# A change to a kernel

A Trainium2 kernel in Tile. Each change is traced through the code before it is run; then its result is given, and at the end why.

## The inputs

From the reference program:

~~~python
kernel_name = 'mk_adj_preln_d2_adj_128_2a0b0d'
def setup_inputs(seed: int = 0):
    np.random.seed(seed)
    _w = jnp.asarray
    def _rec_inputs():
        import jax
        import jax.numpy as jnp
        _gk = jax.random.key(seed)
        x = -0.000929 + 1 * jax.random.normal(jax.random.fold_in(_gk, 1), (3327, 128), jnp.float32)
        _w = (1.0 + jnp.arange(3327, dtype=jnp.float32)) ** -0.5
        _w = _w / _w.mean()
        _pij = jnp.clip(0.00240457 * _w[:, None] * _w[None, :], 0.0, 1.0)
        _a = jax.random.uniform(jax.random.fold_in(_gk, 2), (3327, 3327)) < _pij
        _af = _a.astype(jnp.float32)
        adj = _af
        return x, adj
    x, adj = _rec_inputs()
    def _L0_gnn_setup():
        import jax, jax.numpy as jnp
        import numpy as np
        N, C_IN, C_OUT = (8192, 128, 128)
        BN_EPS = 1e-05
        EDGE_PROB = 0.004
        key = jax.random.key(seed)
        k1, k2, k3, k4, k5, k6 = jax.random.split(key, 6)
        node_features = jax.random.normal(k1, (N, C_IN), dtype=jnp.float32)
        adjacency_matrix = (jax.random.uniform(k2, (N, N)) < EDGE_PROB).astype(jnp.float32)
        s = 1.0 / np.sqrt(C_IN)
        W_n = jax.random.uniform(k3, (C_OUT, C_IN), jnp.float32, -s, s)
        b_n = jax.random.uniform(k4, (C_OUT,), jnp.float32, -s, s)
        W_c = jax.random.uniform(k5, (C_OUT, C_IN), jnp.float32, -s, s)
        b_c = jax.random.uniform(k6, (C_OUT,), jnp.float32, -s, s)
        gamma = jnp.ones((C_OUT,), jnp.float32)
        beta = jnp.zeros((C_OUT,), jnp.float32)
        return {'node_features': node_features, 'adjacency_matrix': adjacency_matrix, 'W_n': W_n, 'b_n': b_n, 'W_c': W_c, 'b_c': b_c, 'gamma': gamma, 'beta': beta}
    _L0_gnn_all = _L0_gnn_setup()
    _L0_gnn_in = {k: v for k, v in _L0_gnn_all.items() if k in ('W_n', 'b_n', 'W_c', 'b_c', 'gamma', 'beta', )}
    del _L0_gnn_all
    def _L1_gnn_setup():
        import jax, jax.numpy as jnp
        import numpy as np
        N = 1024
        D = 128
        H = 8
        key = jax.random.key(seed)
        ks = jax.random.split(key, 7)
        s = (D * H) ** (-0.5)
        return {'x': jax.random.normal(ks[0], (N, D), dtype=jnp.float32), 'spatial_encoding': jax.random.normal(ks[1], (N, N), dtype=jnp.float32), 'edge_encoding': jax.random.normal(ks[2], (N, N), dtype=jnp.float32), 'Wq': jax.random.normal(ks[3], (D * H, D), dtype=jnp.float32) * s, 'Wk': jax.random.normal(ks[4], (D * H, D), dtype=jnp.float32) * s, 'Wv': jax.random.normal(ks[5], (D * H, D), dtype=jnp.float32) * s, 'Wo': jax.random.normal(ks[6], (D, D * H), dtype=jnp.float32) * s}
    _L1_gnn_all = _L1_gnn_setup()
    _L1_gnn_in = {k: v for k, v in _L1_gnn_all.items() if k in ('Wq', 'Wk', 'Wv', 'Wo', )}
    del _L1_gnn_all
    return {
        "x": x,
        "adj": adj,
        "L0_gnn_W_n": _L0_gnn_in["W_n"],
        "L0_gnn_b_n": _L0_gnn_in["b_n"],
        "L0_gnn_W_c": _L0_gnn_in["W_c"],
        "L0_gnn_b_c": _L0_gnn_in["b_c"],
        "L0_gnn_gamma": _L0_gnn_in["gamma"],
        "L0_gnn_beta": _L0_gnn_in["beta"],
        "L1_gnn_Wq": _L1_gnn_in["Wq"],
        "L1_gnn_Wk": _L1_gnn_in["Wk"],
        "L1_gnn_Wv": _L1_gnn_in["Wv"],
        "L1_gnn_Wo": _L1_gnn_in["Wo"],
    }
~~~

## The kernel

This version passes the check below. Parts that the changes do not touch are left out, as marked.

~~~python
import math
from contextlib import ExitStack
import concourse.bass as bass
import concourse.tile as tile
from concourse import bass_isa, mybir
from concourse.masks import make_identity
from concourse._compat import with_exitstack
F32 = mybir.dt.float32
F32R = mybir.dt.float32r
I32 = mybir.dt.int32
AF = mybir.ActivationFunctionType
ALU = mybir.AluOpType
AX = mybir.AxisListType
PSUM = bass.MemoryType.PSUM
DRAM = bass.MemoryType.DRAM
N = 3327
D = 128
H = 8
P = 128
NC = 26
T = N * D
NP = NC * P
NB = 512
G = 4
EPS = 1e-5
HALF = 0.5 / math.sqrt(D)
SAFE = 30.0
SU = NC // 2
WC = 19
CH = 4 * NP // D
NG = D // G
EARLY = 3
def pieces(r):
    return [(p0, p1) for p0, p1 in ((0, r // 16 * 16), (r // 16 * 16, r)) if p1 > p0]
# ... lines 35 to 52 left out
):
# ... lines 54 to 58 left out
    blocks = [(n0, min(NB, N - n0)) for n0 in range(0, N, NB)]
    const = ctx.enter_context(tc.tile_pool(name="const", bufs=1))
    dram = ctx.enter_context(tc.tile_pool(name="dram", bufs=1, space=DRAM))
    TP = T + P
    qT = dram.tile([2 * H, TP], F32, name="qT")
    kT = dram.tile([2 * H, TP], F32, name="kT")
    sT = dram.tile([1, T + H], F32, name="sT")
    v1 = dram.tile([TP, H + 1], F32, name="v1")
    att = dram.tile([TP, H], F32, name="att")
    wd = dram.tile([NC - WC, P, N], F32, name="wd")
    xd = dram.tile([NP, D], F32, name="xd")
    hd = dram.tile([P, NP], F32, name="hd")
# ... lines 71 to 74 left out
    ident = const.tile([P, P], F32, name="ident")
    make_identity(nc, ident)
    ones = const.tile([P, P], F32, name="ones")
    nc.vector.memset(ones, 1.0)
    eps = const.tile([P, 1], F32, name="eps")
    nc.vector.memset(eps, EPS)
    wqk = [const.tile([P, H * D], F32, name=n) for n in ("wq", "wk", "wv")]
    wo = const.tile([P, H, D], F32, name="wo")
    amax = const.tile([P, NC], F32, name="amax")
    norm = const.tile([1, 4], F32, name="norm")
    flag = const.tile([1, 1], I32, name="flag")
    low = const.tile([P, 1], F32, name="low")
    LAG = 2
    PRE = 2
    FROM = 4
    qkp = ctx.enter_context(tc.tile_pool(name="qk", bufs=1))
    ksp = ctx.enter_context(tc.tile_pool(name="ks", bufs=1))
    def tile_set(x):
        q = qkp.tile([P, NP], F32R, name=f"q{x}")
        k = qkp.tile([P, NC, P], F32R, name=f"k{x}")
        v = qkp.tile([P, G, NC, H + 1], F32, name=f"v{x}")
        nc.vector.memset(v[96:, :, NC - 1, :], 0.0)
        return q, k, v
    sets = [tile_set(x) for x in range(2)]
    def q_loads(q, p0, d):
        qs = qT[:, bass.ds(d * N, NP)].rearrange("(a h) n -> a h n", h=H)
        return [(q[p0 + i * H : p0 + (i + 1) * H].bitcast(F32), qs[i // 2]) for i in range(4)]
    def k_loads(k, p0, d, n0, n):
        cols = bass.ds(d * N + n0, n)
        return [
            (k[p0 + i * 2 * H : p0 + (i + 1) * 2 * H].bitcast(F32), kT[:, cols])
            for i in range(2)
        ]
    def loads(tiles, d, alone=False):
        q, k, v = tiles
        W = NC * (H + 1)
        vd = v1b[bass.ds(d, G), :]
        vs = v.rearrange("p b c h -> p b (c h)")
        def dma(*args):
            return lambda: nc.sync.dma_start(*args)
        def batch(b):
            return d + b if b else d
        qs = [
            (lambda a=a: nc.scalar.dma_start(*a)) if alone else dma(*a)
            for b in range(G) for a in q_loads(q, 32 * b, batch(b))
        ]
        vv = [
            dma(vs[p0:p1], vd[:, p0 * W : p1 * W].rearrange("b (p w) -> p b w", w=W))
            for p0, p1 in ((0, 112), (112, P - 1))
        ]
        vv.append(dma(
            vs[P - 1 : P, :, : W - (H + 1)],
            vd[:, (P - 1) * W :].rearrange("b (o w) -> o b w", o=1),
        ))
        todo = []
        for half in range(2):
            if alone and half == 0:
                todo += [qs.pop(0) for _ in range(len(qs))]
            ks = ksp.tile([P, NP // 2], F32R, name="ks")
            for b in range(G):
                todo += [
                    dma(*a)
                    for a in k_loads(ks, 32 * b, batch(b), half * (NP // 2), NP // 2)
                ]
            todo += vv if half == 0 else []
            todo += [qs.pop(0) for _ in range(2) if qs]
            for c in range(0, NC, 4):
                n = min(4, NC - c)
                def sort(ks=ks, c=c, n=n, half=half):
                    (nc.vector if alone and c % 8 else nc.gpsimd).tensor_copy(
                        k[:, c : c + n, half * 64 : half * 64 + 64],
                        ks.bitcast(F32).rearrange("g (p c) -> g c p", c=NC)[:, c : c + n, :],
                    )
                todo.append(sort)
                if qs:
                    todo.append(qs.pop(0))
        assert not qs
        return todo
    def projection(wk, hj, j, s, e, quick, ov):
        bank = yield
        nc.tensor.matmul(
            bank[:CH], hj, wqk[s][:, e * NB : (e + 1) * NB], start=True, stop=True
        )
        yield
        tok = slice(j * CH * D, (j + 1) * CH * D)
        if s == 2:
            nc.vector.tensor_copy(
                ov[:CH, e * 64 : (e + 1) * 64, :H],
                bank[:CH].rearrange("p (u h) -> p u h", h=H),
            )
            yield
            if e:
                nc.sync.dma_start(
                    v1[tok, :].rearrange("(p u) h -> p u h", u=D), ov[:CH]
                )
            return
        o = wk.tile([P, 2, NB], F32R, name="o")
        if quick:
            nc.scalar.copy(o[:CH, 0], bank[:CH])
            nc.vector.tensor_sub(o[:CH, 1], bank[:CH], o[:CH, 0].bitcast(F32))
        else:
            f = wk.tile([P, NB], F32, name="pf")
            nc.vector.tensor_copy(f[:CH], bank[:CH])
            nc.gpsimd.tensor_copy(o[:CH, 0], f[:CH])
            nc.gpsimd.tensor_tensor(
                o[:CH, 1], f[:CH], o[:CH, 0].bitcast(F32), ALU.subtract
            )
        yield
        for a in range(2):
            g = a * H + e * (H // 2)
            nc.sync.dma_start(
                (qT, kT)[s][g : g + H // 2, tok].rearrange("g (p u) -> p g u", u=D),
                o[:CH, a].bitcast(F32).rearrange("p (h u) -> p h u", u=D),
            )
    def projections(wk, hj, j, quick, ov):
        return [projection(wk, hj, j, s, e, quick, ov) for s in range(3) for e in range(2)]
    def outputs(wk, j):
        r = min(CH, N - j * CH)
        t = wk.tile([P, H, D], F32, name="t4")
        nc.sync.dma_start(
            t[:CH].rearrange("p e j -> p (e j)"), atr[j * CH : (j + 1) * CH, :]
        )
        xj = wk.tile([P, D], F32, name="xj")
        nc.sync.dma_start(xj[:CH], xd[j * CH : (j + 1) * CH, :])
        tT = wk.tile([P, H, P], F32, name="t4")
        def turn(e):
            bank = yield
            pt = bank.rearrange("p (i q) -> p i q", i=4)
            for i in range(4):
                nc.tensor.transpose(pt[:, i, :CH], t[:CH, 4 * e + i, :], ident[:CH, :CH])
            yield
            nc.vector.tensor_copy(tT[:, 4 * e : 4 * e + 4, :CH], pt[:, :, :CH])
            yield
        def last():
            bank = yield
            for e in range(H):
                nc.tensor.matmul(
                    bank[:CH, :D], tT[:, e, :CH], wo[:, e, :], start=(e == 0), stop=(e == H - 1)
                )
            yield
            y = wk.tile([P, D], F32, name="y")
            nc.vector.tensor_add(y[:CH], bank[:CH, :D], xj[:CH])
            yield
            for p0, p1 in pieces(r):
                nc.sync.dma_start(out[j * CH + p0 : j * CH + p1, :], y[p0:p1])
        return [turn(0), turn(1), last()]
    def drive(part, bank=None):
        if bank is not None:
            next(part)
            part.send(bank)
        else:
            next(part, None)
    with tc.tile_pool(name="l0", bufs=1) as l0, tc.tile_pool(
        name="l0adj", bufs=3
    ) as ap, tc.tile_pool(name="l0s", bufs=2) as sp, tc.tile_pool(
        name="l0p", bufs=1, space=PSUM
    ) as pp:
        xs = l0.tile([P, NC, D], F32, name="xs")
        A = l0.tile([P, NC, D], F32, name="A")
        B = l0.tile([P, NC, P], F32, name="B")
        C = l0.tile([P, NC, P], F32, name="C")
        A2, B2, C2 = (t.rearrange("p c d -> p (c d)") for t in (A, B, C))
        junk = l0.tile([P, N], mybir.dt.bfloat16, name="junk")
        deg = l0.tile([P, NC], F32, name="deg")
        rdeg = l0.tile([P, NC], F32, name="rdeg")
        wn = l0.tile([P, D], F32, name="wn")
        wc = l0.tile([P, D], F32, name="wc")
        cols = l0.tile([P, 4], F32, name="cols")
        bias = l0.tile([P, 1], F32, name="bias")
        acc = [pp.tile([P, NB], F32, name=f"acc{i}") for i in range(len(blocks))]
        aside = pp.tile([P, NB], F32, name="aside")
# ... lines 246 to 249 left out
        for p0, p1 in pieces(N - (NC - 1) * P):
# ... lines 251 to 260 left out
        st = l0.tile([P, NC, 6], F32, name="ln_st")
        mv = l0.tile([P, NC, 2], F32, name="ln_mv")
        sd = l0.tile([P, NC], F32, name="ln_sd")
        rs = l0.tile([P, NC], F32, name="ln_rs")
        mr = l0.tile([P, NC], F32, name="ln_mr")
        def stats(i, root=True):
            cs = range(4 * i, min(NC, 4 * i + 4))
            for c in cs:
                nc.vector.bn_stats(st[:, c, :], xs[:, c, :])
            for c in cs:
                nc.vector.bn_aggr(mv[:, c, :], st[:, c, :])
            if root:
                roots(4 * i, min(NC, 4 * i + 4))
        def roots(c0, c1):
            nc.scalar.activation(sd[:, c0:c1], mv[:, c0:c1, 1], AF.Sqrt, bias=eps)
        def factors(c0, c1):
            nc.vector.reciprocal(rs[:, c0:c1], sd[:, c0:c1])
            nc.vector.scalar_tensor_tensor(
                mr[:, c0:c1], mv[:, c0:c1, 0], -1.0, rs[:, c0:c1], ALU.mult, ALU.mult
            )
        def normalise(i, dst):
            factors(4 * i, min(NC, 4 * i + 4))
            for c in range(4 * i, min(NC, 4 * i + 4)):
                nc.scalar.activation(
                    dst[:, c, :], xs[:, c, :], AF.Relu,
                    bias=mr[:, c : c + 1], scale=rs[:, c : c + 1],
                )
        def turned(i, src, bank):
            n = min(4, NC - 4 * i)
            pt = bank.rearrange("p (i q) -> p i q", i=4)
            for j in range(n):
                nc.tensor.transpose(pt[:, j, :], src[:, 4 * i + j, :], ident)
            return pt[:, :n, :], slice(4 * i, 4 * i + n)
        NQ = (NC + 3) // 4
# ... lines 295 to 300 left out
        def beside(x):
            if x < NQ:
                pt, cs = turned(x, A, aside)
                nc.scalar.copy(B[:, cs, :], pt)
            elif x < 2 * NQ:
                n0 = (x - NQ) * NB
                w = min(NB, NP - n0)
                nc.tensor.matmul(
                    aside[:, :w], wc, B2[:, n0 : n0 + w], start=True, stop=True
                )
                nc.scalar.activation(
                    C2[:, n0 : n0 + w], aside[:, :w], AF.Identity, bias=bias
                )
            elif x < 2 * NQ + 4:
                i = x - 2 * NQ
                sq = sp.tile([P, NB], F32, name="sq")
                w = wqk[i // 2][:, i % 2 * NB : (i % 2 + 1) * NB]
                nc.gpsimd.tensor_tensor(sq, w, w, ALU.mult)
                nc.tensor.matmul(aside[:1, :], ones[:, :1], sq, start=True, stop=True)
                nc.vector.tensor_reduce(norm[:, i : i + 1], aside[:1, :], AX.X, ALU.max)
        def spread(i):
            n = min(4, NC - 4 * i)
            cs = slice(4 * i, 4 * i + n)
            z = sp.tile([P, 4], F32, name="z")
            nc.vector.tensor_scalar(z[:, :n], deg[:, cs], 0.0, None, ALU.is_equal)
            nc.vector.tensor_add(deg[:, cs], deg[:, cs], z[:, :n])
            nc.vector.reciprocal(rdeg[:, cs], deg[:, cs])
            dg = sp.tile([P, 4, P], F32, name="dg")
            for j in range(n):
                nc.gpsimd.tensor_scalar(
                    dg[:, j, :], ident, rdeg[:, 4 * i + j : 4 * i + j + 1], None, ALU.mult
                )
            nc.tensor.matmul(
                aside[:, : n * P], ones, dg[:, :n, :].rearrange("p i q -> p (i q)"),
                start=True, stop=True,
            )
            nc.scalar.copy(B2[:, 4 * i * P : (4 * i + n) * P], aside[:, : n * P])
        for c in range(NC):
            a = ap.tile([P, 7 * NB], F32, name="a")
# ... lines 340 to 353 left out
            i = c - 2 * NQ - 5
            if 0 <= i < NQ - 2 and 4 * i + 4 <= c:
                spread(i)
        spread(NQ - 2)
        weights = []
        for y, (n0, w) in enumerate(blocks[:EARLY]):
            a = ap.tile([P, 7 * NB], F32, name="a")
# ... lines 361 to 363 left out
        def weigh_early():
            a7, n0, w = weights.pop(0)
            nc.scalar.activation(a7[:, :, :w], a7[:, :, :w], AF.Exp, bias=low, scale=2.0)
            nc.sync.dma_start(
                wd[:, :, n0 : n0 + w].rearrange("c p n -> p c n"), a7[:, :, :w]
            )
        top = l0.tile([P, 1], F32, name="top")
        nc.vector.tensor_reduce(top, amax, AX.X, ALU.max)
        nc.tensor.transpose(aside[:1, :P], top, ident)
        b = l0.tile([1, 6], F32, name="bound")
# ... lines 374 to 379 left out
        nc.vector.tensor_scalar(
            b[:, 0:1], b[:, 0:1], (1.001 * D * H * HALF) ** 2, None, ALU.mult
        )
        nc.vector.tensor_reduce(b[:, 1:2], aside[:1, :P], AX.X, ALU.max)
        nc.vector.tensor_scalar(b[:, 2:3], b[:, 1:2], -1.0, SAFE / 2, ALU.mult, ALU.add)
        nc.vector.tensor_tensor(b[:, 3:4], b[:, 2:3], b[:, 2:3], ALU.mult)
        nc.vector.tensor_tensor(b[:, 3:4], b[:, 0:1], b[:, 3:4], ALU.is_le)
        nc.vector.tensor_scalar(b[:, 2:3], b[:, 2:3], 0.0, None, ALU.is_ge)
        nc.vector.tensor_tensor(b[:, 2:3], b[:, 2:3], b[:, 3:4], ALU.mult)
        nc.vector.tensor_scalar(flag, b[:, 2:3], -1.0, 1.0, ALU.mult, ALU.add)
        for i in range(2):
            nc.vector.tensor_scalar(
                b[:, 4 + i : 5 + i], b[:, 2:3], 1e30, -1e30, ALU.mult, ALU.add
            )
        nc.tensor.matmul(aside[:, :2], ones[:1, :P], b[:, 4:6], start=True, stop=True)
        nc.vector.tensor_copy(low, aside[:, :1])
        spread(NQ - 1)
        bst = l0.tile([P, NQ, 6], F32, name="bn_st")
        bmv = l0.tile([P, 2], F32, name="bn_mv")
        scale = l0.tile([P, 1], F32, name="bn_scale")
        shift = l0.tile([P, 1], F32, name="bn_shift")
        nc.vector.memset(A2[:, N:NP], 0.0)
        def hidden(i):
            n0, w = blocks[i]
            s = slice(n0, n0 + w)
            nc.vector.tensor_tensor(A2[:, s], acc[i][:, :w], C2[:, s], ALU.add)
            nc.vector.bn_stats(bst[:, i, :], A2[:, s])
        for i, (n0, w) in enumerate(blocks):
# ... lines 408 to 412 left out
            if i in (3, 6):
# ... lines 414 to 422 left out
        def relu(i):
            n0, w = blocks[i]
            s = slice(n0, n0 + w)
            nc.scalar.activation(A2[:, s], A2[:, s], AF.Relu, bias=shift, scale=scale)
        def residual(i):
            pt, cs = turned(i, A, acc[i])
            nc.vector.tensor_add(xs[:, cs, :], xs[:, cs, :], pt)
            nc.sync.dma_start(
                xd.rearrange("(c p) d -> p c d", p=P)[:, cs, :], xs[:, cs, :]
            )
        def second_norm(i, engine):
            for c in range(4 * i, min(NC, 4 * i + 4)):
                engine.tensor_scalar(
                    C[:, c, :], xs[:, c, :], rs[:, c : c + 1], mr[:, c : c + 1],
                    ALU.mult, ALU.add,
                )
        def columns(i, scalar):
            pt, cs = turned(i, C, acc[i])
            if scalar:
                nc.scalar.activation(B[:, cs, :], pt, AF.Relu)
            else:
                nc.vector.tensor_scalar(B[:, cs, :], pt, 0.0, None, ALU.max)
        def keep_columns(i0, i1):
            s = slice(4 * i0 * P, min(NC, 4 * i1) * P)
            nc.sync.dma_start(hd[:, s], B2[:, s])
        ov0 = l0.tile([P, D, H + 1], F32, name="ov0")
        nc.gpsimd.memset(ov0, 1.0)
        def project_now(j, banks):
            todo = projections(sp, B2[:, j * CH : (j + 1) * CH], j, True, ov0)
            for p, b in zip(todo, banks):
                drive(p, b)
            for p in todo:
                drive(p)
                drive(p)
# ... lines 457 to 468 left out
        residual(2)
        project_now(0, [acc[j] for j in (6, 5, 4, 0)] + [aside, acc[1]])
        first = loads(sets[0], 0, True)
        for start in first:
            start()
        for i in range(4, NQ):
            relu(i)
        for i in range(2, NQ):
# ... lines 477 to 483 left out
        for i in range(1, NQ):
            columns(i, i % 2 == 0)
        keep_columns(0, NQ)
        project_now(1, [acc[j] for j in (0, 1, 2, 3, 4, 5)])
        weigh_early()
    def weigh(tiles, av, w, e, b, c, first, last):
        nc.tensor.matmul(
            av[32 * b : 32 * b + H + 1, :w], tiles[2][:, b, c, :], e,
            start=first, stop=last,
        )
    def finish(rp, av, d0, n0, w):
        avs = rp.tile([P, NB], F32, name="avs")
        nc.vector.tensor_copy(avs[:, :w], av[:, :w])
        yield
        J = 4 if w == NB else 3
        R = w // J
        pt = av.rearrange("p (j q) -> p j q", j=4)
# ... lines 501 to 506 left out
        ri = rp.tile([P, G, 4], F32, name="ri")
        nc.vector.tensor_scalar(ri[:R, :, :J], pv[:R, :, :J, H], 1e-30, None, ALU.max)
        nc.vector.reciprocal(ri[:R, :, :J], ri[:R, :, :J])
        o = rp.tile([P, G, 4, H], F32, name="oq")
# ... lines 511 to 523 left out
    def rows_of(c):
        return min(P, N - c * P)
    with tc.tile_pool(name="zero", bufs=1) as zp:
        z = zp.tile([P, H], F32, name="zeros")
        nc.gpsimd.memset(z, 0.0)
        nc.gpsimd.dma_start(att[T:, :], z)
    def attention():
        with tc.tile_pool(name="adj", bufs=4) as ap, tc.tile_pool(
            name="adw", bufs=3
        ) as wp, tc.tile_pool(name="exd", bufs=3) as ep, tc.tile_pool(
            name="exf", bufs=4
        ) as fp, tc.tile_pool(
            name="res", bufs=2
        ) as rp, tc.tile_pool(name="wk", bufs=2) as wk, tc.tile_pool(
            name="wk1", bufs=1
        ) as wk1, tc.tile_pool(name="psc", bufs=3, space=PSUM) as psc, tc.tile_pool(
            name="pav", bufs=1, space=PSUM
        ) as pav:
            avs2 = [pav.tile([P, NB], F32, name=f"av{x}") for x in range(2)]
            for av in avs2:
                nc.vector.memset(av, 0.0)
            ov = wk1.tile([P, D, H + 1], F32, name="ov")
            nc.gpsimd.memset(ov, 1.0)
            if True:
# ... lines 548 to 551 left out
                def at(i):
                    return i * G
                def pairs(s):
                    last = s == SU - 1
                    plain = [(j // 2, j % 2) for j in range(3 * s, 3 * s + 3 - last)]
                    rest = [(WC + s // 2, 1 - s % 2)]
                    return plain, rest + ([(NC - 1, 0)] if last else [])
# ... lines 559 to 569 left out
                def fetch(x):
                    while wanted and wanted[0][0] <= x:
                        _, kind, i, y, c = wanted.pop(0)
                        n0, w = blocks[y]
                        if kind:
                            a = wp.tile([P, NB], F32, name="wt")
                            nc.sync.dma_start(a[:, :w], wd[c - WC, :, n0 : n0 + w])
                        else:
                            a = ap.tile([P, 2, NB], F32, name="at")
                            n = min(2, WC - 2 * c)
                            nc.sync.dma_start(
                                a[:, :n, :w], adjr[:, 2 * c : 2 * c + n, n0 : n0 + w]
                            )
                        have[kind, i, y, c] = a
                def product(i, y, c, half):
                    q, k, _ = sets[i % 2]
                    n0, w = blocks[y]
                    we = w + w % 2
                    p = psc.tile([P, 2, NB], F32, name="s")
                    for x in range(2):
                        rs = slice(64 * half + 32 * x, 64 * half + 32 * x + 32)
                        nc.tensor.matmul(
                            p[:, x, :we], k[rs, c, :], q[rs, n0 : n0 + we],
                            start=True, stop=True,
                        )
                    return p
                waiting, ending, pending = [], [], []
                late = None
                def more_weights(i, y, s):
                    k, phase = s // 3, s % 3
                    if i or y + 1 >= len(blocks) or y + 1 < EARLY or k > 3:
                        return
                    n0, w = blocks[y + 1]
                    c = WC + 2 * k
                    n = min(2, NC - c)
                    if phase == 0:
                        have["w"] = wk.tile([P, 2, NB], F32, name="t4")
                        nc.sync.dma_start(
                            have["w"][:, :n, :w], adjr[:, c : c + n, n0 : n0 + w]
                        )
                    elif phase == 1:
                        a = have["w"][:, :n, :w]
                        nc.scalar.activation(a, a, AF.Exp, bias=low, scale=2.0)
                    else:
                        nc.sync.dma_start(
                            wd[c - WC : c - WC + n, :, n0 : n0 + w].rearrange("c p n -> p c n"),
                            have["w"][:, :n, :w],
                        )
                def beside(i, y, s):
                    if (y, s) == (0, 3) and i + 2 < NG:
                        j = i + 2
                        hj = wk.tile([P, CH], F32, name="hj")
                        nc.sync.dma_start(hj, hd[:, j * CH : (j + 1) * CH])
                        extra.extend(projections(wk, hj, j, False, ov))
                    if (y, s) == (2, 12) and i:
                        extra.extend(outputs(wk, i - 1))
                    if s in (6, 9) and extra:
                        drive(extra[0], avs2[(i * len(blocks) + y + 1) % 2])
                    if s in (7, 10) and extra:
                        drive(extra[0])
                    if s in (8, 11) and extra:
                        drive(extra.pop(0))
                extra = []
                def second(part):
                    (i, y, s), es = waiting[0]
                    n0, w = blocks[y]
                    av = avs2[(i * len(blocks) + y) % 2]
                    ps = sum(pairs(s), [])
                    for j in (0, 1) if part == 0 else (2, 3):
                        c, half = ps[j]
                        for x in range(2):
                            weigh(
                                sets[i % 2], av, w, es[j][:, x, :w], 2 * half + x, c,
                                s == 0 and part == 0, s == SU - 1 and part == 1,
                            )
                    if part:
                        waiting.pop(0)
                        if s == SU - 1:
                            ending.append(finish(rp, av, at(i), n0, w))
                def step():
                    for g in ending[:1]:
                        if next(g, g) is g:
                            ending.pop(0)
                for x, (i, y, s) in enumerate(steps):
                    n0, w = blocks[y]
                    fetch(x + PRE)
                    k = x - i * SU * len(blocks) - FROM
                    if k == 0 and i + 1 < NG:
                        pending = loads(sets[(i + 1) % 2], at(i + 1))
                        total = len(pending)
                    while pending and (total - len(pending)) * (SU * len(blocks) - FROM - 4) <= k * total:
                        pending.pop(0)()
                    more_weights(i, y, s)
                    due = len(waiting) == LAG
                    plain, rest = pairs(s)
                    d = ep.tile([P, 3, 2, NB], F32, name="d")
                    es = [d[:, j] for j in range(len(plain))]
                    def add(j, p):
                        c = plain[j][0]
                        nc.vector.scalar_tensor_tensor(
                            d[:, j, :, :w], p[:, :, :w], HALF,
                            have[0, i, y, c // 2][:, c % 2, :w]
                            .unsqueeze(1).to_broadcast([P, 2, w]),
                            ALU.mult, ALU.add,
                        )
                    def weighted(c, half):
                        f = fp.tile([P, 2, NB], F32, name="f")
                        p = product(i, y, c, half)
                        nc.scalar.activation(
                            f[:, :, :w], p[:, :, :w], AF.Exp, bias=low, scale=2.0 * HALF
                        )
                        nc.gpsimd.tensor_tensor(
                            f[:, :, :w], f[:, :, :w],
                            have[1, i, y, c][:, :w].unsqueeze(1).to_broadcast([P, 2, w]),
                            ALU.mult,
                        )
                        es.append(f)
# ... lines 687 to 693 left out
                    beside(i, y, s)
                    add(1, product(i, y, *plain[1]))
                    if len(rest) > 1:
                        weighted(*rest[1])
                    else:
                        add(2, product(i, y, *plain[2]))
                    if due:
                        second(1)
                    def late(d=d, w=w, n=len(plain)):
                        flat = d[:, :n].rearrange("p j x n -> p (j x) n")[:, :, :w]
                        nc.scalar.activation(flat, flat, AF.Exp, bias=low, scale=2.0)
                    waiting.append(((i, y, s), es))
                late()
                while waiting:
                    second(0)
                    step()
# ... lines 710 to 716 left out
    def attention_shifted():
        with tc.tile_pool(name="shq", bufs=1) as shp, tc.tile_pool(
            name="adjs", bufs=2
        ) as ap, tc.tile_pool(name="exs", bufs=4) as ep, tc.tile_pool(
            name="ress", bufs=2
        ) as rp, tc.tile_pool(name="pscs", bufs=3, space=PSUM) as psc, tc.tile_pool(
            name="pavs", bufs=1, space=PSUM
        ) as pav:
            avs2 = [pav.tile([P, NB], F32, name=f"avs{x}") for x in range(2)]
# ... lines 726 to 729 left out
            with tc.For_i(0, D, G) as d0:
                for start in loads(tiles, d0):
                    start()
                sh = shp.tile([P, N], F32, name="sh")
# ... lines 734 to 738 left out
                for y, (n0, w) in enumerate(blocks):
# ... lines 740 to 742 left out
                    def retire():
                        c, e = waiting.pop(0)
                        for b in range(G):
                            weigh(tiles, av, w, e[:, b, :w], b, c, c == 0, c == NC - 1)
                    for c in range(NC):
                        if c % 2 == 0:
                            a = ap.tile([P, 2, NB], F32, name="ats")
                            nc.sync.dma_start(a[:, :, :w], adjr[:, c : c + 2, n0 : n0 + w])
                        e = ep.tile([P, G, NB], F32, name="e")
# ... lines 752 to 754 left out
                        for b0 in range(0, G, 2):
                            s = psc.tile([P, 2, NB], F32, name="ss")
# ... lines 757 to 768 left out
                            nc.vector.scalar_tensor_tensor(
                                e[:r, b0 : b0 + 2, :w],
                                s[:r, :, :w],
                                HALF,
# ... lines 773 to 775 left out
                        nc.scalar.activation(e[:r, :, :w], e[:r, :, :w], AF.Exp, scale=2.0)
                        waiting.append((c, e))
                        if len(waiting) > LAG:
                            retire()
                    while waiting:
                        retire()
                    for _ in finish(rp, av, d0, n0, w):
                        pass
    def general():
        with tc.tile_pool(name="gw", bufs=2) as wk, tc.tile_pool(name="gv", bufs=1) as gv, tc.tile_pool(
            name="gp", bufs=1, space=PSUM
        ) as gp:
            banks = [gp.tile([P, NB], F32, name=f"g{i}") for i in range(6)]
            ov = gv.tile([P, D, H + 1], F32, name="gov")
            nc.gpsimd.memset(ov, 1.0)
            for j in range(NG):
                hj = wk.tile([P, CH], F32, name="hj")
                nc.sync.dma_start(hj, hd[:, j * CH : (j + 1) * CH])
                for p, b in zip(projections(wk, hj, j, True, ov), banks):
                    drive(p, b)
                    drive(p)
                    drive(p)
        with tc.tile_pool(name="sh", bufs=1) as sh, tc.tile_pool(
            name="shw", bufs=2
        ) as shw, tc.tile_pool(name="shp", bufs=2, space=PSUM) as shp, tc.tile_pool(
            name="sht", bufs=1, space=PSUM
        ) as sht:
            with tc.For_i(0, D, 1) as d:
                q8 = sh.tile([4 * H, NP], F32R, name="q8")
                k8 = sh.tile([4 * H, NP], F32R, name="k8")
                for args in q_loads(q8, 0, d) + k_loads(k8, 0, d, 0, NP):
                    nc.sync.dma_start(*args)
                big = sh.tile([P, NC, 4], F32, name="big")
                nc.vector.memset(big, 0.0)
                for c in range(NC):
                    r = rows_of(c)
                    a = shw.tile([P, N], F32, name="sa")
                    nc.sync.dma_start(a[:r], adj[c * P : c * P + r, :])
                    for i, m0 in enumerate(range(0, N, 2 * NB)):
                        w = min(2 * NB, N - m0)
                        p = shp.tile([P, 2 * NB], F32, name="sp")
# ... lines 817 to 824 left out
                        nc.vector.scalar_tensor_tensor(
                            a[:r, m0 : m0 + w], p[:r, :w], HALF, a[:r, m0 : m0 + w],
                            ALU.mult, ALU.add,
                        )
                        nc.vector.tensor_reduce(
                            big[:r, c, i : i + 1], a[:r, m0 : m0 + w], AX.X, ALU.max
                        )
                most = sh.tile([P, NC], F32, name="most")
                nc.vector.tensor_reduce(most, big, AX.X, ALU.max)
                pt = sht.tile([NC, P], F32, name="st")
                nc.tensor.transpose(pt, most, ident)
                shift = sh.tile([NC, P], F32, name="shift")
                nc.scalar.mul(shift, pt, -1.0 / HALF)
                nc.sync.dma_start(
                    sT[:, bass.ds(d * N, (NC - 1) * P)].rearrange(
                        "o (c p) -> (o c) p", p=P
# ... lines 841 to 848 left out
        with tc.tile_pool(name="gw2", bufs=2) as wk, tc.tile_pool(
            name="gp2", bufs=1, space=PSUM
        ) as gp:
            banks = [gp.tile([P, NB], F32, name=f"h{i}") for i in range(3)]
# ... lines 853 to 861 left out
def kernel(**inputs):
# ... lines 863 to 867 left out
    def padded(m):
        return np.concatenate([m, np.zeros((NC * P - N, N), m.dtype)])
    def by_h(w):
        return w.reshape(D, H, D).transpose(2, 1, 0).reshape(D, H * D)
# ... lines 872 to 888 left out
    args = [
        nc.dram_tensor(n, v.shape, mybir.dt.from_np(v.dtype), kind="ExternalInput").ap()
        for n, v in arrays.items()
    ]
    out = nc.dram_tensor("out", (N, D), F32, kind="ExternalOutput").ap()
# ... lines 894 to 898 left out
~~~

## The check

Each version is built for the chip and then run in the instruction-level simulator with its race detector on. The run must end, and the outputs must be finite and agree with the reference within bounds. A version can fail by a data race, a semaphore race, a deadlock, NaN or inf, wrong values, a read of memory that it has not written, or a refusal by the build. The simulator fills memory that was never written with NaN and refuses most reads of bytes that still belong to an earlier tile. Tile gives a tile its slot at its first write; tiles of one tag take their slots in the order in which the code first writes them, while other ready work may be reordered; a deadlock over slots is found when the kernel is built.

## Change 1, to the kernel above

~~~diff
--- before.py
+++ after.py
@@ -83,10 +83,11 @@
     amax = const.tile([P, NC], F32, name="amax")
     norm = const.tile([1, 4], F32, name="norm")
     flag = const.tile([1, 1], I32, name="flag")
-    low = const.tile([P, 1], F32, name="low")
-    LAG = 2
+    low_half = const.tile([P, 2], F32, name="low_half")
+    low = low_half[:, 0:1]
+    LAG = 3
     PRE = 2
-    FROM = 4
+    FROM = [3 * SU] + [LAG + 1] * (NG - 1)
     qkp = ctx.enter_context(tc.tile_pool(name="qk", bufs=1))
     ksp = ctx.enter_context(tc.tile_pool(name="ks", bufs=1))
     def tile_set(x):
@@ -105,31 +106,27 @@
             (k[p0 + i * 2 * H : p0 + (i + 1) * 2 * H].bitcast(F32), kT[:, cols])
             for i in range(2)
         ]
-    def loads(tiles, d, alone=False):
-        q, k, v = tiles
+    def v_loads(v, d):
         W = NC * (H + 1)
         vd = v1b[bass.ds(d, G), :]
         vs = v.rearrange("p b c h -> p b (c h)")
+        return [
+            (vs[p0:p1], vd[:, p0 * W : p1 * W].rearrange("b (p w) -> p b w", w=W))
+            for p0, p1 in ((0, 112), (112, P - 1))
+        ] + [(
+            vs[P - 1 : P, :, : W - (H + 1)],
+            vd[:, (P - 1) * W :].rearrange("b (o w) -> o b w", o=1),
+        )]
+    def loads(tiles, d):
+        q, k, v = tiles
         def dma(*args):
             return lambda: nc.sync.dma_start(*args)
         def batch(b):
             return d + b if b else d
-        qs = [
-            (lambda a=a: nc.scalar.dma_start(*a)) if alone else dma(*a)
-            for b in range(G) for a in q_loads(q, 32 * b, batch(b))
-        ]
-        vv = [
-            dma(vs[p0:p1], vd[:, p0 * W : p1 * W].rearrange("b (p w) -> p b w", w=W))
-            for p0, p1 in ((0, 112), (112, P - 1))
-        ]
-        vv.append(dma(
-            vs[P - 1 : P, :, : W - (H + 1)],
-            vd[:, (P - 1) * W :].rearrange("b (o w) -> o b w", o=1),
-        ))
+        qs = [dma(*a) for b in range(G) for a in q_loads(q, 32 * b, batch(b))]
+        vv = [dma(*a) for a in v_loads(v, d)]
         todo = []
         for half in range(2):
-            if alone and half == 0:
-                todo += [qs.pop(0) for _ in range(len(qs))]
             ks = ksp.tile([P, NP // 2], F32R, name="ks")
             for b in range(G):
                 todo += [
@@ -141,7 +138,7 @@
             for c in range(0, NC, 4):
                 n = min(4, NC - c)
                 def sort(ks=ks, c=c, n=n, half=half):
-                    (nc.vector if alone and c % 8 else nc.gpsimd).tensor_copy(
+                    nc.gpsimd.tensor_copy(
                         k[:, c : c + n, half * 64 : half * 64 + 64],
                         ks.bitcast(F32).rearrange("g (p c) -> g c p", c=NC)[:, c : c + n, :],
                     )
@@ -150,7 +147,7 @@
                     todo.append(qs.pop(0))
         assert not qs
         return todo
-    def projection(wk, hj, j, s, e, quick, ov):
+    def projection(wk, hj, j, s, e, quick, ov, factor):
         bank = yield
         nc.tensor.matmul(
             bank[:CH], hj, wqk[s][:, e * NB : (e + 1) * NB], start=True, stop=True
@@ -169,12 +166,18 @@
                 )
             return
         o = wk.tile([P, 2, NB], F32R, name="o")
+        factor = 1.0 if s else factor
         if quick:
-            nc.scalar.copy(o[:CH, 0], bank[:CH])
-            nc.vector.tensor_sub(o[:CH, 1], bank[:CH], o[:CH, 0].bitcast(F32))
+            nc.scalar.activation(o[:CH, 0], bank[:CH], AF.Copy, scale=factor)
+            nc.vector.scalar_tensor_tensor(
+                o[:CH, 1], bank[:CH], factor, o[:CH, 0].bitcast(F32), ALU.mult, ALU.subtract
+            )
         else:
             f = wk.tile([P, NB], F32, name="pf")
-            nc.vector.tensor_copy(f[:CH], bank[:CH])
+            if s:
+                nc.vector.tensor_copy(f[:CH], bank[:CH])
+            else:
+                nc.vector.tensor_scalar(f[:CH], bank[:CH], factor, None, ALU.mult)
             nc.gpsimd.tensor_copy(o[:CH, 0], f[:CH])
             nc.gpsimd.tensor_tensor(
                 o[:CH, 1], f[:CH], o[:CH, 0].bitcast(F32), ALU.subtract
@@ -186,8 +189,10 @@
                 (qT, kT)[s][g : g + H // 2, tok].rearrange("g (p u) -> p g u", u=D),
                 o[:CH, a].bitcast(F32).rearrange("p (h u) -> p h u", u=D),
             )
-    def projections(wk, hj, j, quick, ov):
-        return [projection(wk, hj, j, s, e, quick, ov) for s in range(3) for e in range(2)]
+    def projections(wk, hj, j, quick, ov, factor):
+        return [
+            projection(wk, hj, j, s, e, quick, ov, factor) for s in (1, 0, 2) for e in range(2)
+        ]
     def outputs(wk, j):
         r = min(CH, N - j * CH)
         t = wk.tile([P, H, D], F32, name="t4")
@@ -354,7 +359,6 @@
             i = c - 2 * NQ - 5
             if 0 <= i < NQ - 2 and 4 * i + 4 <= c:
                 spread(i)
-        spread(NQ - 2)
         weights = []
         for y, (n0, w) in enumerate(blocks[:EARLY]):
             a = ap.tile([P, 7 * NB], F32, name="a")
@@ -369,7 +373,6 @@
             )
         top = l0.tile([P, 1], F32, name="top")
         nc.vector.tensor_reduce(top, amax, AX.X, ALU.max)
-        nc.tensor.transpose(aside[:1, :P], top, ident)
         b = l0.tile([1, 6], F32, name="bound")
         for i in range(2):
             nc.vector.tensor_tensor(
@@ -380,20 +383,19 @@
         nc.vector.tensor_scalar(
             b[:, 0:1], b[:, 0:1], (1.001 * D * H * HALF) ** 2, None, ALU.mult
         )
-        nc.vector.tensor_reduce(b[:, 1:2], aside[:1, :P], AX.X, ALU.max)
-        nc.vector.tensor_scalar(b[:, 2:3], b[:, 1:2], -1.0, SAFE / 2, ALU.mult, ALU.add)
-        nc.vector.tensor_tensor(b[:, 3:4], b[:, 2:3], b[:, 2:3], ALU.mult)
-        nc.vector.tensor_tensor(b[:, 3:4], b[:, 0:1], b[:, 3:4], ALU.is_le)
-        nc.vector.tensor_scalar(b[:, 2:3], b[:, 2:3], 0.0, None, ALU.is_ge)
-        nc.vector.tensor_tensor(b[:, 2:3], b[:, 2:3], b[:, 3:4], ALU.mult)
-        nc.vector.tensor_scalar(flag, b[:, 2:3], -1.0, 1.0, ALU.mult, ALU.add)
-        for i in range(2):
-            nc.vector.tensor_scalar(
-                b[:, 4 + i : 5 + i], b[:, 2:3], 1e30, -1e30, ALU.mult, ALU.add
-            )
-        nc.tensor.matmul(aside[:, :2], ones[:1, :P], b[:, 4:6], start=True, stop=True)
-        nc.vector.tensor_copy(low, aside[:, :1])
-        spread(NQ - 1)
+        def set_flag():
+            nc.tensor.transpose(aside[:1, :P], top, ident)
+            nc.vector.tensor_reduce(b[:, 1:2], aside[:1, :P], AX.X, ALU.max)
+            nc.vector.tensor_scalar(b[:, 2:3], b[:, 1:2], -1.0, SAFE / 2, ALU.mult, ALU.add)
+            nc.vector.tensor_tensor(b[:, 3:4], b[:, 2:3], b[:, 2:3], ALU.mult)
+            nc.vector.tensor_tensor(b[:, 3:4], b[:, 0:1], b[:, 3:4], ALU.is_le)
+            nc.vector.tensor_scalar(b[:, 2:3], b[:, 2:3], 0.0, None, ALU.is_ge)
+            nc.vector.tensor_tensor(b[:, 2:3], b[:, 2:3], b[:, 3:4], ALU.mult)
+            nc.vector.tensor_scalar(flag, b[:, 2:3], -1.0, 1.0, ALU.mult, ALU.add)
+            nc.vector.tensor_scalar(b[:, 4:5], b[:, 2:3], 1e30, -1e30, ALU.mult, ALU.add)
+            nc.vector.tensor_scalar(b[:, 5:6], b[:, 2:3], HALF, None, ALU.mult)
+            nc.tensor.matmul(aside[:, :2], ones[:1, :P], b[:, 4:6], start=True, stop=True)
+            nc.vector.tensor_copy(low_half, aside[:, :2])
         bst = l0.tile([P, NQ, 6], F32, name="bn_st")
         bmv = l0.tile([P, 2], F32, name="bn_mv")
         scale = l0.tile([P, 1], F32, name="bn_scale")
@@ -410,7 +412,11 @@
             nc.tensor.matmul(acc[i][:, :w], wn, B2[:, s], start=True, stop=True)
             if i >= 1:
                 hidden(i - 1)
-            if i in (3, 6):
+            if i in (0, 2):
+                spread(NQ - 2 + i // 2)
+            if i == 3:
+                set_flag()
+            if i in (4, 6):
                 weigh_early()
         hidden(NQ - 1)
         nc.vector.bn_aggr(bmv, bst.rearrange("p i s -> p (i s)"))
@@ -448,7 +454,7 @@
         ov0 = l0.tile([P, D, H + 1], F32, name="ov0")
         nc.gpsimd.memset(ov0, 1.0)
         def project_now(j, banks):
-            todo = projections(sp, B2[:, j * CH : (j + 1) * CH], j, True, ov0)
+            todo = projections(sp, B2[:, j * CH : (j + 1) * CH], j, True, ov0, low_half[:CH, 1:2])
             for p, b in zip(todo, banks):
                 drive(p, b)
             for p in todo:
@@ -468,11 +474,24 @@
         stats(1, False)
         residual(2)
         project_now(0, [acc[j] for j in (6, 5, 4, 0)] + [aside, acc[1]])
-        first = loads(sets[0], 0, True)
-        for start in first:
-            start()
+        q, k, v = sets[0]
+        ks = sets[1][1].rearrange("p c n -> p (c n)")
+        for b in range(G):
+            for args in k_loads(ks, 32 * b, b, 0, NP):
+                nc.sync.dma_start(*args)
+        for args in v_loads(v, 0):
+            nc.sync.dma_start(*args)
         for i in range(4, NQ):
             relu(i)
+        for b in range(G):
+            for args in q_loads(q, 32 * b, b):
+                nc.scalar.dma_start(*args)
+        for x, c in enumerate(range(0, NC, 4)):
+            n = min(4, NC - c)
+            (nc.scalar.copy if x % 2 else nc.gpsimd.tensor_copy)(
+                k[:, c : c + n, :],
+                ks.bitcast(F32).rearrange("g (p c) -> g c p", c=NC)[:, c : c + n, :],
+            )
         for i in range(2, NQ):
             if i > 2:
                 residual(i)
@@ -484,7 +503,6 @@
         for i in range(1, NQ):
             columns(i, i % 2 == 0)
         keep_columns(0, NQ)
-        project_now(1, [acc[j] for j in (0, 1, 2, 3, 4, 5)])
         weigh_early()
     def weigh(tiles, av, w, e, b, c, first, last):
         nc.tensor.matmul(
@@ -530,8 +548,8 @@
     def attention():
         with tc.tile_pool(name="adj", bufs=4) as ap, tc.tile_pool(
             name="adw", bufs=3
-        ) as wp, tc.tile_pool(name="exd", bufs=3) as ep, tc.tile_pool(
-            name="exf", bufs=4
+        ) as wp, tc.tile_pool(name="exd", bufs=4) as ep, tc.tile_pool(
+            name="exf", bufs=5
         ) as fp, tc.tile_pool(
             name="res", bufs=2
         ) as rp, tc.tile_pool(name="wk", bufs=2) as wk, tc.tile_pool(
@@ -616,19 +634,20 @@
                             have["w"][:, :n, :w],
                         )
                 def beside(i, y, s):
-                    if (y, s) == (0, 3) and i + 2 < NG:
-                        j = i + 2
+                    for j in [1, 2] if i == 0 else [i + 2] if i + 2 < NG else []:
+                        if (y, s) != (0 if i else 3 * (j - 1), 3):
+                            continue
                         hj = wk.tile([P, CH], F32, name="hj")
                         nc.sync.dma_start(hj, hd[:, j * CH : (j + 1) * CH])
-                        extra.extend(projections(wk, hj, j, False, ov))
+                        extra.extend(projections(wk, hj, j, False, ov, low_half[:CH, 1:2]))
+                    if s in (8, 11) and extra:
+                        drive(extra[0])
+                    if s in (9, 12) and extra:
+                        drive(extra.pop(0))
+                    if s in (7, 10) and extra:
+                        drive(extra[0], avs2[(i * len(blocks) + y + 1) % 2])
                     if (y, s) == (2, 12) and i:
                         extra.extend(outputs(wk, i - 1))
-                    if s in (6, 9) and extra:
-                        drive(extra[0], avs2[(i * len(blocks) + y + 1) % 2])
-                    if s in (7, 10) and extra:
-                        drive(extra[0])
-                    if s in (8, 11) and extra:
-                        drive(extra.pop(0))
                 extra = []
                 def second(part):
                     (i, y, s), es = waiting[0]
@@ -653,11 +672,11 @@
                 for x, (i, y, s) in enumerate(steps):
                     n0, w = blocks[y]
                     fetch(x + PRE)
-                    k = x - i * SU * len(blocks) - FROM
+                    k = x - i * SU * len(blocks) - FROM[i]
                     if k == 0 and i + 1 < NG:
                         pending = loads(sets[(i + 1) % 2], at(i + 1))
                         total = len(pending)
-                    while pending and (total - len(pending)) * (SU * len(blocks) - FROM - 4) <= k * total:
+                    while pending and (total - len(pending)) * (SU * len(blocks) - FROM[i] - 4) <= k * total:
                         pending.pop(0)()
                     more_weights(i, y, s)
                     due = len(waiting) == LAG
@@ -667,16 +686,16 @@
                     def add(j, p):
                         c = plain[j][0]
                         nc.vector.scalar_tensor_tensor(
-                            d[:, j, :, :w], p[:, :, :w], HALF,
+                            d[:, j, :, :w],
                             have[0, i, y, c // 2][:, c % 2, :w]
                             .unsqueeze(1).to_broadcast([P, 2, w]),
-                            ALU.mult, ALU.add,
+                            SAFE / 2, p[:, :, :w], ALU.min, ALU.add,
                         )
                     def weighted(c, half):
                         f = fp.tile([P, 2, NB], F32, name="f")
                         p = product(i, y, c, half)
                         nc.scalar.activation(
-                            f[:, :, :w], p[:, :, :w], AF.Exp, bias=low, scale=2.0 * HALF
+                            f[:, :, :w], p[:, :, :w], AF.Exp, scale=2.0
                         )
                         nc.gpsimd.tensor_tensor(
                             f[:, :, :w], f[:, :, :w],
@@ -691,17 +710,17 @@
                     if due:
                         second(0)
                     step()
-                    beside(i, y, s)
                     add(1, product(i, y, *plain[1]))
                     if len(rest) > 1:
                         weighted(*rest[1])
                     else:
                         add(2, product(i, y, *plain[2]))
+                    beside(i, y, s)
                     if due:
                         second(1)
                     def late(d=d, w=w, n=len(plain)):
                         flat = d[:, :n].rearrange("p j x n -> p (j x) n")[:, :, :w]
-                        nc.scalar.activation(flat, flat, AF.Exp, bias=low, scale=2.0)
+                        nc.scalar.activation(flat, flat, AF.Exp, scale=2.0)
                     waiting.append(((i, y, s), es))
                 late()
                 while waiting:
@@ -769,7 +788,7 @@
                             nc.vector.scalar_tensor_tensor(
                                 e[:r, b0 : b0 + 2, :w],
                                 s[:r, :, :w],
-                                HALF,
+                                1.0,
                                 a[:r, c % 2, :w].unsqueeze(1).to_broadcast([r, 2, w]),
                                 ALU.mult, ALU.add,
                             )
@@ -791,7 +810,7 @@
             for j in range(NG):
                 hj = wk.tile([P, CH], F32, name="hj")
                 nc.sync.dma_start(hj, hd[:, j * CH : (j + 1) * CH])
-                for p, b in zip(projections(wk, hj, j, True, ov), banks):
+                for p, b in zip(projections(wk, hj, j, True, ov, HALF), banks):
                     drive(p, b)
                     drive(p)
                     drive(p)
@@ -823,7 +842,7 @@
                                 start=True, stop=True,
                             )
                         nc.vector.scalar_tensor_tensor(
-                            a[:r, m0 : m0 + w], p[:r, :w], HALF, a[:r, m0 : m0 + w],
+                            a[:r, m0 : m0 + w], p[:r, :w], 1.0, a[:r, m0 : m0 + w],
                             ALU.mult, ALU.add,
                         )
                         nc.vector.tensor_reduce(
@@ -834,7 +853,7 @@
                 pt = sht.tile([NC, P], F32, name="st")
                 nc.tensor.transpose(pt, most, ident)
                 shift = sh.tile([NC, P], F32, name="shift")
-                nc.scalar.mul(shift, pt, -1.0 / HALF)
+                nc.scalar.mul(shift, pt, -1.0)
                 nc.sync.dma_start(
                     sT[:, bass.ds(d * N, (NC - 1) * P)].rearrange(
                         "o (c p) -> (o c) p", p=P
~~~

### Trace

1. Hunks in order.
 - `low_half` replaces `low`; `LAG` becomes 3, `FROM` a list.
 - `v_loads` is split out; `loads` loses `alone`.
 - `projection` gains `factor` (tiles `o`, `pf`); order becomes k, q, v.
 - `spread(5)`, `spread(6)` and the flag chain move into the block loop (bank `aside`); `weigh_early` runs at i = 4, 6.
 - Set 0 is loaded through `sets[1][1]`; `project_now(1)` is removed.
 - `exd` grows 3 to 4, `exf` 4 to 5.
 - `beside` gets new slots and moves; `add`, `weighted` and `late` lose `HALF`/`low`; the shifted path uses 1.0.

2. `low_half`. Is it written before each read? `set_flag()` copies `aside[:, :2]` into it at i = 3. The readers are `weigh_early` at i = 4, 6 and at the end, `project_now(0)` after the loop, and attention. `b` is a late-bound name in `set_flag`; `for b in range(G)` rebinds it only after the call. `flag` is written in the same function. Closed by call order.

3. The moved spreads. NQ = 7, so i = 0 runs `spread(5)` and i = 2 runs `spread(6)`, columns 2560..3071 and 3072..3327. The printed matmul of block i reads `B2[:, s]`, and blocks 5 and 6 come later. Lines 408 to 412 are partly left out; the shown use is per block. The adjacency loop still covers spreads 0..4 (c = 19..23, i = c - 19). All `aside` users are ordered by tile dependencies.

4. Factor arithmetic. `b[:, 5:6]` = ok * HALF is broadcast by a K = 1 matmul with ones. For s = 0, high = round(bank * factor) and low = bank * factor - high: in `project_now`, with `quick` set, ACT scales and DVE does mult then subtract with a [104,1] pointer. Both start at partition 0, and only one tensor input is PSUM. k uses 1.0. Scores p thus carry HALF once. `AF.Copy` with a pointer scale: the Trainium skill's ScalarE page gives func(scale * in + bias) with immediate or [128,1] operands, and says Copy gets its own operand handling in the back end. That leaves a small build risk, not a shown fault.

5. Exponents. Before: exp(2(HALF p + adj) + low). Now: exp(2(min(adj, 15) + p')). The inputs have adj in {0, 1}, so the min changes nothing. `weighted` gives exp(2p') times wd = exp(2 adj + low). If ok = 0, q is 0, the exponent is at most 30 and stays finite. The operand order in `add` is in0 = SBUF broadcast, scalar 15, in1 = PSUM: one PSUM input. In `general`, q is reprojected with HALF, the stored shift is -max and the multiplier is 1.0; consistent in the printed lines.

6. Staging through `sets[1][1]`. It is [128, 26, 128] F32R, flattened to [128, 3328]. `k_loads(ks, 32*b, b, 0, NP)` writes rows 32b..32b+31 for b = 0..3, hence all 128. The last column is 3*3327 + 3328 = 13309, while projection 0 supplies 104*128 = 13312. The sorts run over c = 0, 4, .., 24 with n = 4 and finally 2, covering all 26 chunks and all 128 columns. ScalarE and GpSimd write disjoint chunks, SBUF only. The later writer of k1 is `loads` at x = 39; tile history orders it after the sort reads. V keeps the zero at partition 127, chunk 25, from `tile_set`.

7. Does projection 1 reach DRAM before set 1 loads? hj is fetched at (0,3). Parts start at s = 7, 10, continue at 8, 11 and end at 9, 12: two per block, six by (2,12), x = 38. `FROM[0]` = 39, so `loads(sets[1], 4)` is written after it. Its columns reach 7*3327 + 3328 = 26617, at most 26624. hd is fully written by `keep_columns(0, NQ)`. Closed, by one step.

8. Later projections. j = 2 starts at (3,3) and ends at (5,12); it is needed at i = 1, step 4. At i = 1, j = 3 ends at (2,12), where the pop precedes `outputs` entering `extra`; these three parts end at (4,9). Could an s = 8 drive hit a part without a bank? Entries arrive only at s = 3, or at s = 12 after the pops, so s = 7 comes first. `FROM` has 32 entries for i = 0..31. The pacing divisor is 91 - 39 - 4 = 48, so the loads empty at x = 87; otherwise 83, also position 87.

9. Set overwrite. With LAG 3, the last step of i-1 is consumed at position 2 of i, and loads over that set start at 4. Closed.

10. Bank sharing. The previous block's last `second(1)` is at s = 2, so `finish` advances at s = 3, 4, 5, 6 before `beside` uses that av at s = 7. Formerly this was s = 2..5 with the drive at 6: again four advances. Parts of `finish` are left out, yet the count is equal. The drive at s = 10 is read at 11, and the av's own first weigh comes at s = 3 of the next block. Its s = 0 matmuls hit quadrants 0,1 (half 0) and 2,3 (half 1) with start set, so each is reset.

11. Slots. At step x, d of x-3..x are live: four, bufs 4. f: one each, two at s = 12. At s = 12 that is 3 + 2 = 5; at s = 2 of the next block it is 2 + 3 = 5. bufs 5 suffices, so no slot cycle. PSUM: 3*2 + 2 = 8 banks. `t4` at i = 0 meets no `outputs`.

12. Space in attention, bytes per partition. const: 512 + 512 + 12288 + 4096 + small padded 256 = 17664. Sets: 2*(13312 + 13312 + 3744) = 60736. ks 6656. adj 16384, adw 6144, exd 4*12288 = 49152, exf 5*4096 = 20480. res, visible: 2*(2048 + 64 + 512) = 5248. wk: 2*(416 + 4096 + 2048 + 4096 + 512 + 512) = 23360. ov 4608. Sum: 85056 + 125376 = 210432. The Trainium skill's SBUF page gives about 208 KiB, leaving about 2,400. Left-out lines of `finish` might hold another tile; the visible total fits.

13. Weighing. No read-before-write, lost update or slot cycle was found. The riskiest new access is the borrowed k1 staging together with projection 1 moved into attention; `FROM = [3 * SU]` and the pops at s = 9, 12 close it. The remaining doubts are the space margin of about 2,400 bytes and the pointer scale on Copy, both build matters. The forecast is a pass.

Verdict before the run: it passes the check (chance of passing: 82 in 100).

### Result

The version passed the check. It also gave the right result on a Trainium2 chip.

## Why change 1 passed

A near version read memory that it had not written, or went out of bounds:

~~~text
RuntimeError: Attempt to read data for sbuf tensor t4_92325 (id: 10585) accessed memory that's potentially conflicting with
  - t4_89363 (line 204, id: 10250)
~~~

From that version to this one:

~~~diff
--- before.py
+++ after.py
@@ -641,6 +641,4 @@
                         nc.sync.dma_start(hj, hd[:, j * CH : (j + 1) * CH])
                         extra.extend(projections(wk, hj, j, False, ov, low_half[:CH, 1:2]))
-                    if (y, s) == (2, 12) and i:
-                        extra.extend(outputs(wk, i - 1))
                     if s in (8, 11) and extra:
                         drive(extra[0])
@@ -649,4 +647,6 @@
                     if s in (7, 10) and extra:
                         drive(extra[0], avs2[(i * len(blocks) + y + 1) % 2])
+                    if (y, s) == (2, 12) and i:
+                        extra.extend(outputs(wk, i - 1))
                 extra = []
                 def second(part):
~~~

The place most easily broken is the queue `extra` in `beside`. The change moves the popping slots to `if s in (9, 12) and extra`, so one falls on s = 12, the step at which `outputs(wk, i - 1)` is queued. For i = 1 to 29 the sixth projection part is still at the head there and is popped. For i = 30 and 31, `i + 2 < NG` is false, so `extra` is empty. The version that passed extends `extra` after the pop test, so `turn(0)` first meets s = 7, where it gets a bank.

In the near version the extension came first. At (2,12) of i = 30, `drive(extra.pop(0))` then ran `turn(0)` only to its first `yield` and discarded it. `turn(1)` still wrote `tT[:, 4:8]`, but nothing wrote `tT[:, 0:4]`, which `last()` multiplies by `wo`. Both `t` and `tT` carry the name `t4`, and the message reports a `t4` read that hits an earlier `t4`. Counted from the hunk headers, its line 204 is `tT = wk.tile(...)`, so the earlier tile is the `tT` of an earlier `outputs` call. The message does not name the half that was read, but `tT[:, 0:4]` is the part that the code leaves unwritten.

The code decides the case: a part must be driven first with a bank. The kernel before the change popped at s = 8 and 11, so no pop met s = 12.

The trace in hindsight. The forecast was right. Step 8 decided it, with entries arriving "at s = 12 after the pops"; it asked about an unbanked drive at s = 8 and traced i = 1, where either order pops the same part. The exposed case, an empty `extra` at i = 30 and 31, was not traced, and step 13 ranked another access as riskiest.

One false number, in step 8: "otherwise 83, also position 87". The list has 16 + 16 + 3 + 14 = 49 entries, so with the divisor 83 the last leaves at k = 82, position 86; no harm. Step 4 also credits the ScalarE page with the remark on Copy's operand handling, which stands on the Trainium skill's page on the ScalarE activation tables.

Steps 10 and 12 leaned on `finish`, partly left out. The pass settles the doubt about the space margin and the pointer scale on `AF.Copy`, the latter on the chip too.

To carry over. When the step slots of a shared queue of generators move, check whether an enqueue now shares a step with a pop, and trace the iterations in which the queue is otherwise empty, here the last two.
